# Layer 3: exponentials computed in wider batches, and the broadcast of the t row partly moved into the chosen branch

A Trainium2 kernel in raw Bass, reviewed for correctness before it was run.

## The reference

~~~python
import numpy as np
import jax
import jax.numpy as jnp
def _softmax(x, axis=-1):
    return jax.nn.softmax(x, axis=axis)
def _gelu(x):
    return jax.nn.gelu(x, approximate=True)
def _silu(x):
    return jax.nn.silu(x)
def _sigmoid(x):
    return jax.nn.sigmoid(x)
def _layernorm(x, axis=-1, eps=1e-05):
    m = jnp.mean(x, axis=axis, keepdims=True)
    v = jnp.var(x, axis=axis, keepdims=True)
    return (x - m) / jnp.sqrt(v + eps)
def _scatter_add(tgt, idx, src, axis=0):
    return tgt.at[idx].add(src)
def _segment_sum(src, seg, n):
    return jax.ops.segment_sum(src, seg, n)
kernel_name = 'mk_adj_preln_d4_adj_r2_5a9217'
def setup_inputs(seed: int=0):
    np.random.seed(seed)
    _w = jnp.asarray
    def _rec_inputs():
        import jax
        import jax.numpy as jnp
        _gk = jax.random.key(seed)
        x = 0.0002141 + 1 * jax.random.normal(jax.random.fold_in(_gk, 1), (2048, 128), jnp.float32)
        _a = jax.random.bernoulli(jax.random.fold_in(_gk, 2), 0.000976562, (2048, 2048))
        _af = _a.astype(jnp.float32)
        adj = _af
        return (x, adj)
    x, adj = _rec_inputs()
    def _L0_gnn_setup():
        import jax, jax.numpy as jnp
        import numpy as np
        N = 3072
        IN_F = 128
        OUT_F = 128
        H = 4
        OUT_PER_HEAD = OUT_F // H
        ALPHA = 0.2
        NEG_BIG = -9000000000000000.0
        key = jax.random.key(seed)
        k1, k2, k3, k4 = jax.random.split(key, 4)
        h_mat = jax.random.normal(k1, (N, IN_F), dtype=jnp.float32)
        adj = (jax.random.uniform(k2, (N, N)) < 0.05).astype(jnp.float32)
        weight = jax.random.normal(k3, (IN_F, H * OUT_PER_HEAD), dtype=jnp.float32) * (1.0 / np.sqrt(IN_F))
        att_weight = jax.random.normal(k4, (H, 2 * OUT_PER_HEAD), dtype=jnp.float32) * (1.0 / np.sqrt(OUT_PER_HEAD))
        return {'h_mat': h_mat, 'adj': adj, 'weight': weight, 'att_weight': att_weight}
    _L0_gnn_all = _L0_gnn_setup()
    _L0_gnn_in = {k: v for k, v in _L0_gnn_all.items() if k in ('weight', 'att_weight')}
    del _L0_gnn_all
    def _L1_gnn_setup():
        import jax, jax.numpy as jnp
        import numpy as np
        N, E, D = (4096, 4096, 128)
        key = jax.random.key(seed)
        k1, k2 = jax.random.split(key)
        X = jax.random.normal(k1, (N, D), dtype=jnp.float32)
        H = jax.random.uniform(k2, (N, E), dtype=jnp.float32)
        return {'X': X, 'H': H}
    _L1_gnn_all = _L1_gnn_setup()
    _L1_gnn_in = {k: v for k, v in _L1_gnn_all.items() if k in ()}
    del _L1_gnn_all
    def _L2_gnn_setup():
        import jax, jax.numpy as jnp
        import numpy as np
        N, C_IN, C_OUT, K = (4096, 128, 128, 3)
        key = jax.random.key(seed)
        k1, k2, k3 = jax.random.split(key, 3)
        x = jax.random.normal(k1, (N, C_IN), dtype=jnp.float32)
        L = jax.random.normal(k2, (N, N), dtype=jnp.float32) / np.sqrt(N).astype(np.float32)
        W = jax.random.normal(k3, (K, C_OUT, C_IN), dtype=jnp.float32) / np.sqrt(C_IN).astype(np.float32)
        return {'x': x, 'L': L, 'W': W}
    _L2_gnn_all = _L2_gnn_setup()
    _L2_gnn_in = {k: v for k, v in _L2_gnn_all.items() if k in ('W',)}
    del _L2_gnn_all
    def _L3_gnn_setup():
        import jax, jax.numpy as jnp
        import numpy as np
        N_NODE = 2048
        N_FEA_IN = 128
        N_FEA_OUT = 128
        key = jax.random.key(seed)
        k_x, k_a, k_w, k_att = jax.random.split(key, 4)
        stdv_w = 1.0 / np.sqrt(N_FEA_OUT)
        stdv_a = 1.0 / np.sqrt(2 * N_FEA_OUT)
        X = jax.random.normal(k_x, (N_NODE, N_FEA_IN), dtype=jnp.float32)
        A = jax.random.uniform(k_a, (N_NODE, N_NODE), dtype=jnp.float32)
        W = jax.random.uniform(k_w, (N_FEA_IN, N_FEA_OUT), minval=-stdv_w, maxval=stdv_w, dtype=jnp.float32)
        a = jax.random.uniform(k_att, (1, 2 * N_FEA_OUT), minval=-stdv_a, maxval=stdv_a, dtype=jnp.float32)
        return {'X': X, 'A': A, 'W': W, 'a': a}
    _L3_gnn_all = _L3_gnn_setup()
    _L3_gnn_in = {k: v for k, v in _L3_gnn_all.items() if k in ('W', 'a')}
    del _L3_gnn_all
    return {'x': x, 'adj': adj, 'L0_gnn_weight': _L0_gnn_in['weight'], 'L0_gnn_att_weight': _L0_gnn_in['att_weight'], 'L2_gnn_W': _L2_gnn_in['W'], 'L3_gnn_W': _L3_gnn_in['W'], 'L3_gnn_a': _L3_gnn_in['a']}
def reference(x, adj, L0_gnn_weight, L0_gnn_att_weight, L2_gnn_W, L3_gnn_W, L3_gnn_a):
    import jax
    import jax.numpy as jnp
    def _L0_gnn_ref(h_mat, adj, weight, att_weight):
        import jax, jax.numpy as jnp
        import numpy as np
        N = 3072
        IN_F = 128
        OUT_F = 128
        H = 4
        OUT_PER_HEAD = OUT_F // H
        ALPHA = 0.2
        NEG_BIG = -9000000000000000.0
        n = h_mat.shape[0]
        wh = jnp.matmul(h_mat, weight).reshape(n, H, OUT_PER_HEAD)
        a_src = att_weight[:, :OUT_PER_HEAD]
        a_dst = att_weight[:, OUT_PER_HEAD:]
        logit_parent = jnp.einsum('nhf,hf->nh', wh, a_src)
        logit_child = jnp.einsum('nhf,hf->nh', wh, a_dst)
        e = jax.nn.leaky_relu(logit_parent[:, None, :] + logit_child[None, :, :], ALPHA)
        att = jnp.where(adj[..., None] > 0, e, NEG_BIG)
        att = jax.nn.softmax(att, axis=1)
        h_prime = jnp.einsum('njh,jhf->nhf', att, wh)
        return h_prime.reshape(n, -1)
    def _L1_gnn_ref(X, H):
        import jax, jax.numpy as jnp
        import numpy as np
        N, E, D = (4096, 4096, 128)
        msg = jnp.matmul(H.T, X)
        inv_deg = 1.0 / H.sum(axis=0)
        inv_deg = jnp.where(jnp.isinf(inv_deg), 0.0, inv_deg)
        return msg * inv_deg[:, None]
    def _L2_gnn_ref(x, L, W):
        import jax, jax.numpy as jnp
        import numpy as np
        N, C_IN, C_OUT, K = (4096, 128, 128, 3)
        k = W.shape[0]
        T0 = x
        T1 = L @ x
        out = T0 @ W[0].T
        if k > 1:
            out = out + T1 @ W[1].T
        for j in range(2, k):
            T2 = 2.0 * (L @ T1) - T0
            out = out + T2 @ W[j].T
            T0, T1 = (T1, T2)
        return out
    def _L3_gnn_ref(X, A, W, a):
        import jax, jax.numpy as jnp
        import numpy as np
        N_NODE = 2048
        N_FEA_IN = 128
        N_FEA_OUT = 128
        XW = jnp.matmul(X, W)
        f = W.shape[1]
        s_col = jnp.matmul(XW, a[0, :f])
        s_row = jnp.matmul(XW, a[0, f:])
        Z1 = jax.nn.leaky_relu(s_row[:, None] + s_col[None, :], negative_slope=0.01)
        den = jnp.exp(Z1)
        num = jnp.matmul(A, den)
        att = jnp.where(num != 0, den / jnp.where(num != 0, num, 1.0), 0.0)
        H = jnp.matmul(A, jnp.matmul(att, XW))
        return H
    h = jnp.maximum(_layernorm(x, axis=-1), 0.0)
    x = x + _L0_gnn_ref(h, adj, L0_gnn_weight, L0_gnn_att_weight)
    h = jnp.maximum(_layernorm(x, axis=-1), 0.0)
    x = x + _L1_gnn_ref(h, adj)
    h = jnp.maximum(_layernorm(x, axis=-1), 0.0)
    x = x + _L2_gnn_ref(h, adj, L2_gnn_W)
    h = jnp.maximum(_layernorm(x, axis=-1), 0.0)
    x = x + _L3_gnn_ref(h, adj, L3_gnn_W, L3_gnn_a)
    return x
_drawn_inputs = setup_inputs
def setup_inputs(seed=0):
    import zlib
    import numpy as np
    out = dict(_drawn_inputs(seed))
    spreads = {}
    factors = {'L0_gnn_att_weight': 3.122}
    for name, (base, spread) in spreads.items():
        noise = np.random.default_rng([zlib.crc32(name.encode()), seed]).standard_normal(out[name].shape)
        drawn = base * np.exp(spread * noise) if base else spread * noise
        out[name] = jnp.asarray(drawn.astype(out[name].dtype))
    for name, factor in factors.items():
        out[name] = (out[name] * factor).astype(out[name].dtype)
    return out
~~~

## The kernel before

This version passed the check below.

Parts that the change does not touch are left out, as marked.

~~~python
import math
import concourse.bass as bass
from concourse import mybir
from contextlib import ExitStack
F32 = mybir.dt.float32
F32R = mybir.dt.float32r
I32 = mybir.dt.int32
BF16 = mybir.dt.bfloat16
ALU = mybir.AluOpType
ACT = mybir.ActivationFunctionType
AX_X = mybir.AxisListType.X
P = 128
N = 2048
T = N // P
D = 128
H = 4
F = D // H
F1 = F + 1
HALF = N // 2
HT = T // 2
GT = 4
NG = T // GT
BANK = 512
PW = 3 * D + 2
PC = 3 * D + 1
WC = H * F1 + H
CHUNKS = ((0, 5), (5, 10), (10, 16))
NC = len(CHUNKS)
EPS = 1e-5
TAYLOR = 11
HALVINGS = 3
TINY = 1.2e-38
KB = 1024
LOW = 1.25
def gnn_stack(nc, x, adj, w0, att0, w2, w3, a3, out):
    ctx = ExitStack()
    with ctx:
        def at(name, kb, shape, dt=F32):
            return nc.alloc_sbuf_tensor_at(name, shape, dt, offset=int((kb + LOW) * KB))
        def sem(name):
            return ctx.enter_context(nc.semaphore(name))
        A = at("A", 0, [P, T, N], BF16)
        ATr = at("ATr", 0, [P, T, HALF], F32R)
        AT = at("AT", 64, [P, T, N], BF16)
        X = at("X", 128, [P, T, D])
        WX = at("WX", 136, [P, T, WC])
        WH = WX[:, :, 0:H * F1].rearrange("p t (h f) -> p t h f", f=F1)
        B = 144.5
# ... lines 49 to 66 left out
        O = at("O", B + 57, [P, T, H, F1])
# ... lines 68 to 70 left out
        G = [at(f"G_{b}", B + 4 * b, [P, T, P], BF16) for b in range(2)]
# ... lines 72 to 107 left out
        XW = at("XW", 204, [P, T, D + 2])
        CR = XW[:, :, D:D + 2]
# ... lines 110 to 180 left out
        bank = [ctx.enter_context(nc.psum_tensor(f"bank{i}", [P, BANK], F32)) for i in range(8)]
# ... lines 182 to 195 left out
        proj_banks = sem("proj_banks")
        proj_ready = sem("proj_ready")
        wsum_bank = sem("wsum_bank")
        wsum_ready = sem("wsum_ready")
        logits_ready = sem("logits_ready")
        diag_ready = sem("diag_ready")
        bc_bank = sem("bc_bank")
        bc_copied = sem("bc_copied")
        at_bank = sem("at_bank")
        at_copied = sem("at_copied")
# ... lines 206 to 231 left out
        q3_ready = sem("q3_ready")
        exp3_ready = sem("exp3_ready")
        qt_ready = sem("qt_ready")
        w3_ready = sem("w3_ready")
# ... lines 236 to 285 left out
        CREDIT = {uv_free: 2, p_free: 2, oT_ready: 4, o_turned: 2, o_kept: 2, at_copied: 4, mm_copied: 2,
# ... lines 287 to 289 left out
        def apart(engine):
            engine.sem_inc(passed, 1)
        def choose(engine, layer, by_slots, over_all):
            first = layer == 0
# ... lines 294 to 339 left out
        def _(sp):
# ... lines 341 to 350 left out
            for q in range(NG):
                ts = slice(GT * q, GT * q + GT)
                sp.wait_ge(x_final, q + 1)
                sp.dma_start(outT[:, ts, :], X[:, ts, :]).then_inc(stored, 16)
            sp.wait_ge(stored, 16 * NG)
        @block.gpsimd
        def _(pool):
            for free, count in CREDIT.items():
                pool.sem_inc(free, count)
            nc.gpsimd.memset(ones[:, :], 1.0).then_inc(const_ready, 1)
            nc.gpsimd.memset(zeros[:, :], 0.0).then_inc(const_ready, 1)
# ... lines 362 to 369 left out
            def rstd_of(layer):
                for q in range(NG):
                    ts = slice(GT * q, GT * q + GT)
                    pool.wait_ge(var_ready, NG * layer + q + 1)
                    nc.gpsimd.tensor_tensor(rstd[:, ts], var[:, ts], power[:, ts], ALU.pow).then_inc(rstd_ready, 1)
            def diagonal(dst, col, n):
                if not isinstance(n, int) or n >= 2:
# ... lines 377 to 388 left out
            for q in range(4):
                ts = slice(4 * q, 4 * q + 4)
                nc.gpsimd.tensor_tensor(rest0[:, :, 0:H * F1].rearrange("p t (h f) -> p t h f", f=F1), WH[:, ts, :, :],
                                        vcol[:, ts, :].unsqueeze(3).to_broadcast([P, 4, H, F1]),
                                        ALU.mult).then_inc(pieces0_ready, 1)
                nc.gpsimd.tensor_copy(rest0[:, :, H * F1:WC], WX[:, ts, H * F1:WC]).then_inc(pieces0_ready, 1)
                count += 2
                pool.wait_ge(pieces0_ready, count)
                for k, (dst, x0, x1) in enumerate((
                        (whp[:, ts, 0, :], rest0[:, :, :], None),
                        (rest0[:, :, :], rest0[:, :, :], whp[:, ts, 0, :]),
                        (whp[:, ts, 1, :], rest0[:, :, :], None),
                        (whp[:, ts, 2, :], rest0[:, :, :], whp[:, ts, 1, :]))):
                    if x1 is None:
                        step = nc.gpsimd.tensor_copy(dst, x0)
# ... lines 404 to 408 left out
            def over_all():
                for n in range(16):
                    diagonal(diag[n % 2], c1col[:, n // 4, 4 * (n % 4):4 * (n % 4) + 4], n)
                pool.wait_ge(guard_ready, 5)
                pool.wait_ge(bc_copied, 16)
                with pool.Fori(0, 2) as g:
                    for e in range(2):
# ... lines 416 to 433 left out
                                        .to_broadcast([P, H, P]), ALU.mult).then_inc(rows_ready, 1)
            def by_slots():
                row_diagonals(0, 0)
                row_diagonals(1, 1)
                with pool.Fori(1, HT) as g:
                    for k in range(2):
                        row_diagonals(2 * g + k, k)
                pool.sem_inc(diag_ready, 48)
            choose(pool, 0, by_slots, over_all)
            def rstd_group(layer, q):
                ts = slice(GT * q, GT * q + GT)
                pool.wait_ge(var_ready, NG * layer + q + 1)
                nc.gpsimd.tensor_tensor(rstd[:, ts], var[:, ts], power[:, ts], ALU.pow).then_inc(rstd_ready, 1)
            def even_tile(t, done):
                pool.wait_ge(mm_bank, done)
                nc.gpsimd.tensor_copy(Ar[t % 4][:, :, :], AT[:, :, t * P:t * P + P]).then_inc(ar_even, 1)
            rstd_of(1)
            rstd_of(2)
            for t in range(0, T, 2):
                even_tile(t, T + max(0, t - 3))
            for t in range(0, T, 2):
                even_tile(t, 2 * T + t - 3)
                if t % 4 == 2 and t >= 6:
                    rstd_group(3, t // 4 - 1)
            def t_diagonal(q):
                pool.wait_ge(exp3_ready, q + 1)
                diagonal(diag3[q % 2], t3[:, slice(GT * q, GT * q + GT)], 48 + q)
            t_diagonal(0)
            t_diagonal(1)
            rstd_group(3, NG - 1)
            t_diagonal(2)
            t_diagonal(3)
            def over_all3():
                n0 = 52
                pool.wait_ge(logits_ready, 2)
                pool.wait_ge(qt_ready, NG)
                pool.wait_ge(bc_bank, n0)
                pool.wait_ge(bc_copied, n0)
                for k in range(8):
                    diagonal(diag3[k % 2], (c3, r3)[k // 4][:, 4 * (k % 4):4 * (k % 4) + 4], n0 + k)
                pool.wait_ge(bc_bank, n0 + 8)
                pool.wait_ge(bc_copied, n0 + 8)
                def z_step(jt, s=None):
                    for q in range(2):
                        if s is not None:
                            pool.wait_ge(lo_ready, 2 * s + q + 1)
                            if not isinstance(s, int):
                                apart(pool)
                        nc.gpsimd.tensor_tensor(zb[q][:, :, :],
                                                cB3[:, bass.ds(jt * P, P)].unsqueeze(1).to_broadcast([P, HT, P]),
                                                r3[:, HT * q:HT * q + HT].unsqueeze(2).to_broadcast([P, HT, P]),
                                                ALU.add).then_inc(z_ready, 1)
                def lo_step(s, jt, b):
                    for q in range(2):
                        pool.wait_ge(den_ready, 2 * s + q + 1)
                        qs = slice(HT * q, HT * q + HT)
                        nc.gpsimd.tensor_tensor(den_lo[b][:, qs, :], zb[q][:, :, :], den_hi[b][:, qs, :].bitcast(F32),
                                                ALU.subtract).then_inc(lo_ready, 1)
                    if isinstance(jt, int) and jt == T - 1:
# ... lines 493 to 520 left out
        def _(act):
# ... lines 522 to 549 left out
            def over_all():
                for n in range(16):
                    act.wait_ge(bc_bank, n + 1)
                    nc.scalar.copy(cB[n // 4][:, (n % 4) * BANK:(n % 4 + 1) * BANK], bank[4 + n % 2][:, :]).then_inc(bc_copied, 1)
                with act.Fori(0, 2) as g:
                    for e in range(2):
                        for half in range(2):
                            u = 4 * g + 2 * e + half
                            for k in range(4):
                                n = 16 + 4 * u + k
                                lo = HALF * half + BANK * (k % 2)
                                act.wait_ge(bc_bank, n + 1)
                                nc.scalar.copy((pmB, p2B)[k // 2][:, lo:lo + BANK], bank[4 + k % 2][:, :]).then_inc(bc_copied, 1)
                            act.wait_ge(bc_copied, 16 + 4 * u + 4)
                            act.wait_ge(cur_ready, 6 * g + 3 * e + 3)
                            hs = slice(HALF * half, HALF * half + HALF)
                            for jt in range(T):
                                act.wait_ge(uv_free, T * u + jt + 1)
# ... lines 568 to 589 left out
            def by_slots():
                rounds(act, slot_copies, previous_output)
                copy_output(T - 1)
                act.sem_inc(bc_copied, 48)
            choose(act, 0, by_slots, over_all)
            def products(dst, number, columns, turned=None, projected=None):
# ... lines 596 to 639 left out
            def projected2(q):
                for t in range(GT * q, GT * q + GT):
                    act.wait_ge(proj_banks, 4 + t + 1)
                    nc.scalar.copy(ys[:, t, :], bank[4 + t % 4][:, 0:3 * D]).then_inc(proj_ready, 1)
            def projected3(q):
                act.wait_ge(proj_banks, 4 + T + 2 * q + 1)
                nc.scalar.copy(XW[:, GT * q:GT * q + 3, :].rearrange("p t f -> p (t f)"), bank[4][:, 0:3 * (D + 2)])
                nc.scalar.copy(XW[:, GT * q + 3, :], bank[7][:, 0:D + 2]).then_inc(proj_ready, 1)
                act.wait_ge(proj_ready, 4 + T + q + 1)
                ts = slice(GT * q, GT * q + GT)
                nc.scalar.activation(q3[:, ts].unsqueeze(2), XW[:, ts, D:D + 1], ACT.Exp, scale=0.99).then_inc(q3_ready, 1)
                act.wait_ge(proj_banks, 4 + T + 2 * q + 2)
                js = slice(q * BANK, q * BANK + BANK)
                nc.scalar.activation(qB3[:, js], bank[5][:, :], ACT.Exp, scale=0.99).then_inc(qt_ready, 1)
            for q in range(NG):
# ... lines 655 to 663 left out
            for q in range(NG):
                act.wait_ge(bc_bank, 48 + q + 1)
                nc.scalar.copy(tB3[:, q * BANK:q * BANK + BANK], bank[6 - 4 * (q % 2)][:, :]).then_inc(bc_copied, 1)
            def broadcast_copies(n0):
                act.wait_ge(bc_copied, n0)
                for k in range(8):
                    act.wait_ge(bc_bank, n0 + k + 1)
                    nc.scalar.copy((cB3, rB3)[k // 4][:, (k % 4) * BANK:(k % 4 + 1) * BANK], bank[4 + k % 2][:, :]).then_inc(bc_copied, 1)
                act.wait_ge(bc_copied, n0 + 8)
            def over_all3():
                broadcast_copies(52)
# ... lines 675 to 733 left out
        def _(pe):
# ... lines 735 to 740 left out
            def broadcast(dg, n, b):
                pe.wait_ge(diag_ready, n + 1)
                if not isinstance(n, int) or n >= 2:
                    pe.wait_ge(bc_copied, n - 1)
                nc.tensor.matmul(bank[4 + b][:, :], ones[:, :], dg[b][:, :], start=True, stop=True).then_inc(bc_bank, 1)
            pe.wait_ge(const_ready, 7)
# ... lines 747 to 752 left out
            for t in range(T):
# ... lines 754 to 756 left out
                if t % 4 == 3:
                    last.then_inc(proj_banks, 1)
            pe.wait_ge(proj_ready, 4)
            for t in range(T):
                last = nc.tensor.matmul(bank[7][:, 0:H * F1], ones[:, :], WH[:, t, :, :].rearrange("p h f -> p (h f)"),
# ... lines 762 to 857 left out
            def by_slots():
# ... lines 859 to 861 left out
                rounds(pe, prepare, slot_output)
                pe.sem_inc(bc_bank, 48)
            choose(pe, 0, by_slots, over_all)
            def product(adjacency, pieces, number, columns, turn=None, project=None):
# ... lines 866 to 909 left out
                    last.then_inc(hT_banks, 1)
                return run
            def project2(q):
                pe.wait_ge(hT_ready, 4 + q + 1)
                for t in range(GT * q, GT * q + GT):
                    if t >= 4:
                        pe.wait_ge(proj_ready, 4 + t - 3)
                    k = t % GT
                    nc.tensor.matmul(bank[4 + t % 4][:, 0:3 * D], hTs[q % 2][:, P * k:P * k + P],
                                     W2[:, :, :].rearrange("p k o -> p (k o)"), start=True, stop=True).then_inc(proj_banks, 1)
            def project3(q):
                pe.wait_ge(hT_ready, 8 + q + 1)
                pe.wait_ge(proj_ready, 4 + T + q)
                for k in range(GT):
                    last = nc.tensor.matmul(bank[4 + 3 * (k // 3)][:, (D + 2) * (k % 3):(D + 2) * (k % 3) + D + 2],
                                            hTs3[q % 2][:, P * k:P * k + P], W3[:, :], start=True, stop=True)
                last.then_inc(proj_banks, 1)
                pe.wait_ge(qt_ready, q)
                nc.tensor.matmul(bank[5][:, :], a3B[:, 0, :], hTs3[q % 2][:, :], start=True, stop=True).then_inc(proj_banks, 1)
            product(A, pcs, 0, PC, turn_group(2, 1), project2)
            wide_product(pcs2, 1)
            pe.wait_ge(proj_ready, 4 + T)
            pe.wait_ge(w3_ready, 1)
            wide_product(pcs1, 2, turn_group(3, 2), project3)
            pe.wait_ge(proj_ready, 8 + T)
            pe.wait_ge(over_ready, 2)
            nc.tensor.matmul(bank[7][:, 0:1], ones[:, :], over3[:, :], start=True, stop=True).then_inc(over_bank, 1)
            for q in range(NG):
                pe.wait_ge(diag_ready, 48 + q + 1)
                if q >= 2:
                    pe.wait_ge(bc_copied, 48 + q - 1)
                nc.tensor.matmul(bank[6 - 4 * (q % 2)][:, :], ones[:, :], diag3[q % 2][:, :], start=True,
                                 stop=True).then_inc(bc_bank, 1)
            pe.wait_ge(qt_ready, NG)
            pe.wait_ge(bc_copied, 52)
            def over_all3():
                for k in range(8):
                    broadcast(diag3, 52 + k, k % 2)
                pe.wait_ge(bc_copied, 60)
                for c in range(4):
                    last = nc.tensor.matmul(bank[4 + c][:, :], zeros[:, :], zeros[:, 0:1].to_broadcast([P, BANK]),
                                            start=True, stop=False)
                def num_step(s, jt, b):
                    pe.wait_ge(lo_ready, 2 * s + 2)
                    pe.wait_ge(num_free, 2 * s + 2)
                    for kt in range(T):
                        if isinstance(s, int) and s % T == 0:
                            pe.wait_ge(atr_ready, s + kt + 1)
                        for part, den in enumerate((den_hi, den_lo)):
                            for c in range(2):
                                last = nc.tensor.matmul(bank[2 * b + c][:, :], den[b][:, kt, :],
                                                        ATr[:, kt, BANK * c:BANK * c + BANK],
                                                        start=kt == 0 and part == 0, stop=kt == T - 1 and part == 1)
                                if kt == T - 1 and part == 1:
                                    last.then_inc(num_bank, 1)
                def u_step(s, jt, b, half):
                    pe.wait_ge(xw_cur, s + 1)
                    for c in range(2):
                        pe.wait_ge(att_ready, 2 * s + c + 3)
                        last = nc.tensor.matmul(bank[4 + 2 * half + c][:, :], xwc[b][:, :], mx[c][:, :], start=False,
                                                stop=False)
                    last.then_inc(att_free, 1)
                steps(pe, num_step, u_step)
                for c in range(4):
# ... lines 974 to 999 left out
                pe.wait_ge(denc_ready, 3 * it + 3)
                pe.wait_ge(at3_ready, it + 3)
                pe.wait_ge(t_ready, 4 * it + c + 1)
                for k in range(4):
                    j0 = P * (4 * c + k)
                    for part in range(NC):
                        last = nc.tensor.matmul(bank[c][:, P * k:P * k + P], denc[b][:, part, j0:j0 + P],
                                                ATc3[b][:, part, :], start=part == 0, stop=part == NC - 1)
                last.then_inc(num3_bank, 1)
            def u3(it, b, c):
                pe.wait_ge(att3_ready, 4 * it + c + 9)
                if c == 0:
                    pe.wait_ge(un3_kept, it + 1)
                for k in range(4):
                    last = nc.tensor.matmul(bank[6 + b][:, 0:D], yc[b][c][:, P * k:P * k + P], XW[:, 4 * c + k, 0:D],
                                            start=c == 0 and k == 0, stop=c == 3 and k == 3)
                last.then_inc(att3_used, 1)
            def tile3(it, b):
                for c in range(4):
                    num3(it, b, c)
                    if within(it, -1):
                        u3(it - 1, 1 - b, c)
                if within(it, 2):
                    gather3(it + 2, b)
            def by_slots3():
                pe.wait_ge(rp_ready, 10)
                gather3(0, 0)
                gather3(1, 1)
                sweep(pe, tile3)
                for c in range(4):
                    u3(T - 1, 1, c)
            choose(pe, 3, by_slots3, over_all3)
            wide_product(pcs3, 3)
        @block.vector
        def _(dve):
            done = [0]
            def then(instruction):
                done[0] += 1
                instruction.then_inc(vec, 1)
                dve.wait_ge(vec, done[0])
            def counted(by_slots, over_all):
                before, after = done[0], []
                def run(part):
                    done[0] = before
                    part()
                    after.append(done[0])
                    if done[0] < after[0]:
                        dve.sem_inc(vec, after[0] - done[0])
                    done[0] = after[0]
                return lambda: run(by_slots), lambda: run(over_all)
            def group(q):
                return slice(GT * q, GT * q + GT)
            def moments(q):
                for t in range(GT * q, GT * q + GT):
                    last = nc.vector.bn_stats(stats[:, t, :], X[:, t, :])
                then(last)
                for t in range(GT * q, GT * q + GT):
                    last = nc.vector.bn_aggr(mv[:, t, :], stats[:, t, :])
                then(last)
                nc.vector.tensor_scalar(var[:, group(q)], mv[:, group(q), 1:2].rearrange("p t o -> p (t o)"), EPS, None,
                                        ALU.add).then_inc(var_ready, 1)
            def normal(layer, q, dst):
# ... lines 1062 to 1065 left out
                then(last)
                then(nc.vector.tensor_scalar(dst[:, group(q), :], dst[:, group(q), :], 0.0, None, ALU.max))
                dve.sem_inc(h_ready, 1)
            def split(src, dst, q, tmp):
                d = dst[:, group(q), :]
                then(nc.vector.tensor_copy(d[:, :, 0:D], src))
                then(nc.vector.tensor_tensor(tmp[:, :, :], src, d[:, :, 0:D], ALU.subtract))
                then(nc.vector.tensor_copy(d[:, :, D:2 * D], tmp[:, :, :]))
                then(nc.vector.tensor_tensor(d[:, :, 2 * D:3 * D], tmp[:, :, :], d[:, :, D:2 * D], ALU.subtract))
                dve.sem_inc(pieces_ready, 1)
            def split_wide(src, dst, q):
                hi = dst[:, group(q), 0:D]
                then(nc.vector.tensor_copy(hi, src))
                then(nc.vector.tensor_tensor(dst[:, group(q), D:2 * D], src, hi.bitcast(F32), ALU.subtract))
                dve.sem_inc(pieces_ready, 1)
            def join_wide(src, q, dst):
                then(nc.vector.tensor_tensor(dst[:, :, :], src[q % 2][:, :, D:2 * D], src[q % 2][:, :, 0:D], ALU.add))
                dve.sem_inc(acc_used, 1)
            def normal_group(layer, use, q, ring):
                dve.wait_ge(rstd_ready, NG * layer + q + 1)
# ... lines 1086 to 1092 left out
                then(nc.vector.tensor_scalar(h[:, :, :], h[:, :, :], 0.0, None, ALU.max))
                dve.sem_inc(h_ready, 1)
            def join(src, number, q, dst):
                a = src[q % 2]
                then(nc.vector.tensor_tensor(dst[:, :, :], a[:, :, 2 * D:3 * D], a[:, :, D:2 * D], ALU.add))
                then(nc.vector.tensor_tensor(dst[:, :, :], dst[:, :, :], a[:, :, 0:D], ALU.add))
                dve.sem_inc(acc_used, 1)
            dve.wait_ge(x_loaded, 16)
            for q in range(NG):
# ... lines 1102 to 1112 left out
            for q in range(4):
                dve.wait_ge(proj_banks, q + 1)
                nc.vector.tensor_copy(WH[:, 4 * q:4 * q + 4, :, 0:F],
                                      bank[4 + q][:, :].rearrange("p (t h f) -> p t h f", t=4, h=H)).then_inc(proj_ready, 1)
            dve.wait_ge(proj_ready, 4)
            pr = h0[:, :, :].rearrange("p t (h f) -> p t h f", h=H)
            for k, col in enumerate((pcol, ccol)):
# ... lines 1120 to 1122 left out
            then(nc.vector.tensor_copy(c1col[:, :, :].rearrange("p h t -> p t h"), ccol[:, :, :]))
            dve.sem_inc(logits_ready, 1)
            dve.wait_ge(wsum_bank, 1)
            nc.vector.tensor_copy(wsum[:, :, :].rearrange("p h f -> p (h f)"), bank[7][:, 0:H * F1]).then_inc(wsum_ready, 1)
# ... lines 1127 to 1145 left out
            then(nc.vector.tensor_tensor(WX[:, :, H * F1:WC], ccol[:, :, :], Cs, ALU.subtract))
            dve.sem_inc(guard_ready, 1)
            for it in range(T):
                for grp in range(2):
# ... lines 1150 to 1164 left out
            then(nc.vector.tensor_tensor(over[:, :], over[:, :], spread[:, H:H + 1], ALU.max))
            dve.sem_inc(over_ready, 1)
            nc.vector.tensor_copy(slotb[:, :, :], slots[:, :, :]).then_inc(choice, 1)
            dve.wait_ge(over_bank, 1)
# ... lines 1169 to 1182 left out
            def over_all():
                dve.wait_ge(exp0_ready, 3)
                then(nc.vector.tensor_scalar(cmin[:, :], cmin[:, :], 1.0, None, ALU.subtract))
                for h in range(H):
                    dve.wait_ge(bc_copied, 4 * h + 4)
                    then(nc.vector.tensor_scalar(cB[h][:, :], cB[h][:, :], cmin[:, h:h + 1], None, ALU.subtract))
                for it in range(T):
# ... lines 1190 to 1207 left out
                with dve.Fori(0, 2) as g:
                    for e in range(2):
                        for half in range(2):
                            u = 4 * g + 2 * e + half
                            for jt in range(T):
# ... lines 1213 to 1220 left out
                                dve.wait_ge(p_ready, n + 1)
                                dve.sem_inc(uv_free, 1)
                            dve.wait_ge(o_turned, u + 3)
                            nc.vector.tensor_copy(O[:, HT * half:HT * half + HT, bass.ds(2 * g + e, 1), :].rearrange("p t o f -> p t (o f)"),
# ... lines 1225 to 1258 left out
            for q in range(NG):
                dve.wait_ge(rstd_ready, NG + q + 1)
                nc.vector.scalar_tensor_tensor(var[:, group(q)].unsqueeze(2), mv[:, group(q), 0:1], -1.0,
                                               rstd[:, group(q)].unsqueeze(2), ALU.mult, ALU.mult).then_inc(shift_ready, 1)
                dve.sem_inc(h_ready, 1)
            for q in range(NG):
                dve.wait_ge(h1_ready, q + 1)
                split(h1[:, group(q), :], pcs, q, rest)
            def layer1(q):
                dve.wait_ge(mm_copied, GT * q + GT + 2)
                gq = group(q)
                dg = accs[q % 2][:, :, 3 * D:PC].rearrange("p t o -> p (t o)")
                then(nc.vector.tensor_scalar(inv[:, gq], dg, 0.0, None, ALU.is_equal))
# ... lines 1272 to 1281 left out
            def first_pieces(q):
                dve.wait_ge(proj_ready, 4 + GT * q + GT)
                split_wide(ys[:, group(q), 2 * D:3 * D], pcs2, q)
            for q in range(NG):
                layer1(q)
# ... lines 1287 to 1290 left out
            for q in range(NG):
                dve.wait_ge(mm_copied, T + GT * q + GT + 2)
                join_wide(accs, q, sg)
                then(nc.vector.scalar_tensor_tensor(sg[:, :, :], sg[:, :, :], 2.0, ys[:, group(q), D:2 * D], ALU.mult,
                                                    ALU.add))
                split_wide(sg[:, :, :], pcs1, q)
            def layer2(q):
                dve.wait_ge(mm_copied, 2 * T + GT * q + GT + 2)
                join_wide(accs2, q, sg3)
                then(nc.vector.tensor_tensor(sg3[:, :, :], sg3[:, :, :], ys[:, group(q), 0:D], ALU.add))
                then(nc.vector.tensor_tensor(X[:, group(q), :], X[:, group(q), :], sg3[:, :, :], ALU.add))
                moments(q)
                normal_group(3, 2, q, h3)
            def one_hot3(it, b):
                dve.wait_ge(g3_used, it + 1)
                if not isinstance(it, int):
                    apart(dve)
                nc.vector.tensor_tensor(G3[b][:, :, :], iota[:, :].unsqueeze(1).to_broadcast([P, T, P]),
                                        slotb[:, bass.ds(it, 1), :].rearrange("p o j -> p (o j)").unsqueeze(2)
                                        .to_broadcast([P, T, P]), ALU.is_equal).then_inc(g3_ready, 1)
            one_hot3(0, 0)
            one_hot3(1, 1)
            nc.vector.memset(Eb[:, :, :], 0.0).then_inc(rp_ready, 1)
            nc.vector.tensor_copy(last3[:, :, 0:1], zeros[:, 0:NC].unsqueeze(2)).then_inc(rp_ready, 1)
            nc.vector.tensor_copy(last3[:, :, 1:2], ident[:, P - 1:P].to_broadcast([P, NC]).unsqueeze(2)).then_inc(rp_ready, 1)
            dve.wait_ge(rp_ready, 3)
            nc.vector.tensor_scalar(Eb[:, :, P - 1:P], mk[:, :].unsqueeze(2), 1.0, None, ALU.add).then_inc(rp_ready, 1)
            def exponentials(q):
                dve.wait_ge(proj_ready, 4 + T + q + 1)
                ts = group(q)
                part = 1.0 / (1 << HALVINGS)
                for k, f in enumerate((1.0, 0.01, -0.99)):
                    last = nc.vector.tensor_scalar(x3[:, ts, k:k + 1], XW[:, ts, D + 1:D + 2], f * part, None, ALU.mult)
                then(last)
                then(nc.vector.tensor_scalar(e3[:, ts, :], x3[:, ts, :], 1.0 / math.factorial(TAYLOR), None, ALU.mult))
                for n in range(TAYLOR - 1, 0, -1):
                    then(nc.vector.scalar_tensor_tensor(e3[:, ts, :], e3[:, ts, :], 1.0 / math.factorial(n), x3[:, ts, :],
                                                        ALU.add, ALU.mult))
                then(nc.vector.tensor_scalar(e3[:, ts, :], e3[:, ts, :], 1.0, None, ALU.add))
                for _ in range(HALVINGS):
                    then(nc.vector.tensor_tensor(e3[:, ts, :], e3[:, ts, :], e3[:, ts, :], ALU.mult))
                dve.sem_inc(exp3_ready, 1)
            layer2(0)
            layer2(1)
            exponentials(0)
            layer2(2)
            exponentials(1)
            layer2(3)
            exponentials(2)
            dve.wait_ge(proj_ready, 4 + T + NG)
            then(nc.vector.tensor_tensor(cr2[:, :, :], CR, CR, ALU.mult))
            then(nc.vector.tensor_reduce(over3[:, :], cr2[:, :, :].rearrange("p t k -> p (t k)"), AX_X, ALU.max))
            nc.vector.tensor_scalar(over3[:, :], over3[:, :], 100.0, over[:, 0:1], ALU.is_gt, ALU.max).then_inc(over_ready, 1)
            for col, k in ((c3, 0), (r3, 1)):
                nc.vector.tensor_copy(col[:, :].unsqueeze(2), CR[:, :, k:k + 1])
            nc.vector.tensor_scalar(c3s[:, :].unsqueeze(2), CR[:, :, 0:1], 0.01, None, ALU.mult).then_inc(logits_ready, 1)
            exponentials(3)
            dve.wait_ge(over_bank, 2)
            nc.vector.tensor_scalar(dense3[:, :], bank[7][:, 0:1], 0.0, None, ALU.is_gt).then_inc(choice, 1)
            nc.vector.tensor_tensor(um3[:, :].unsqueeze(2), ul3[:, :, 0:1], mk[:, :].unsqueeze(2), ALU.mult).then_inc(rp_ready, 1)
            nc.vector.tensor_copy(rp[:, :, :, 0], ul3[:, :, :]).then_inc(rp_ready, 1)
            dve.wait_ge(rp_ready, 6)
            nc.vector.tensor_tensor(rest2[:, :, :], ul3[:, :, :], rp[:, :, :, 0], ALU.subtract).then_inc(rp_ready, 1)
            dve.wait_ge(rp_ready, 7)
            nc.vector.tensor_copy(rp[:, :, :, 1], rest2[:, :, :]).then_inc(rp_ready, 1)
            dve.wait_ge(rp_ready, 8)
            nc.vector.tensor_tensor(rest2[:, :, :], rest2[:, :, :], rp[:, :, :, 1], ALU.subtract).then_inc(rp_ready, 1)
            dve.wait_ge(rp_ready, 9)
            nc.vector.tensor_copy(rp[:, :, :, 2], rest2[:, :, :]).then_inc(rp_ready, 1)
            def over_all3():
                def narrow(half, tiles):
                    for kt in tiles:
                        nc.vector.tensor_copy(ATr[:, kt, :], AT[:, kt, HALF * half:HALF * half + HALF]).then_inc(atr_ready, 1)
                narrow(0, range(T))
                def leaky_step(s, jt, b):
                    for q in range(2):
                        dve.wait_ge(z_ready, 2 * s + q + 1)
                        nc.vector.scalar_tensor_tensor(zb[q][:, :, :], zb[q][:, :, :], 0.01, zb[q][:, :, :], ALU.mult,
                                                       ALU.max).then_inc(leaky_ready, 1)
                def rec_step(s, jt, b, half):
                    dve.wait_ge(att_free, s + 2)
                    for c in range(2):
                        dve.wait_ge(num_bank, 2 * s + c + 5)
                        nc.vector.tensor_scalar(mx[c][:, :], bank[2 * b + c][:, :], TINY, None, ALU.max).then_inc(rec_seq, 1)
                        dve.wait_ge(dT_ready, 2 * s + c + 1)
                        nc.vector.tensor_tensor(dT[c][:, :], dT[c][:, :], dv[c][:, :], ALU.max).then_inc(dmax, 1)
                        dve.wait_ge(dmax, 2 * s + c + 1)
# ... lines 1378 to 1387 left out
                for q in range(NG - 1):
                    split_wide(Un[:, group(q), :], pcs3, q)
            def edges3(it, b):
                dve.wait_ge(g3_used, it + 3)
# ... lines 1392 to 1401 left out
                dve.wait_ge(rc_seq, 3 * it + 3)
                dve.sem_inc(e3_copied, 1)
            def den3(it, b, c):
                dve.wait_ge(rc_seq, 3 * it + 3)
# ... lines 1406 to 1428 left out
            def tile3(it, b):
                if within(it, 2):
                    one_hot3(it + 2, b)
                for c in range(4):
# ... lines 1433 to 1442 left out
                    if not within(it, 1) and c < NG - 1:
                        if c == 0:
                            dve.wait_ge(un3_kept, GT * (NG - 1) + 2)
                        split_wide(Un[:, group(c), :], pcs3, c)
                refine(it, b, 3)
            def by_slots3():
# ... lines 1449 to 1452 left out
                for c in range(NC):
                    den3(0, 0, c)
                dve.wait_ge(bc_copied, 52)
                own3(0, 0)
                edges3(1, 1)
                sweep(dve, tile3)
                dve.wait_ge(un3_kept, T + 2)
            choose(dve, 3, *counted(by_slots3, over_all3))
            split_wide(Un[:, group(NG - 1), :], pcs3, NG - 1)
            for q in range(NG):
                dve.wait_ge(mm_copied, 3 * T + GT * q + GT + 2)
                join_wide(accs3, q, s3)
                nc.vector.tensor_tensor(X[:, group(q), :], X[:, group(q), :], s3[:, :, :], ALU.add).then_inc(x_final, 1)
                dve.wait_ge(x_final, q + 1)
_INS = ["x", "adj", "L0_gnn_weight", "L0_gnn_att_weight", "L2_gnn_W", "L3_gnn_W", "L3_gnn_a"]
def kernel(**inputs):
# ... lines 1469 to 1474 left out
    for name in _INS:
        a = np.ascontiguousarray(inputs[name])
        arrays[f"in_{name}"] = a
        args.append(nc.dram_tensor(f"in_{name}", a.shape, mb.dt.from_np(a.dtype), kind="ExternalInput").ap())
    args.append(nc.dram_tensor("out_0", (N, D), mb.dt.float32, kind="ExternalOutput").ap())
# ... lines 1480 to 1483 left out
~~~

## The change

The change shortens the serial stretch before the layer 3 branch. The Vector engine finishes all four `layer2` groups first, computes the exponentials of three groups in one batch, and publishes the branch decision before the last group's exponentials. The Tensor engine broadcasts the first two quarters of the t row before the branch. It does the other two inside the branch, between the first gathers on the slot path, so that those gathers no longer wait for all four copies.

~~~diff
--- before.py
+++ after.py
@@ -457,13 +457,11 @@
                     rstd_group(3, t // 4 - 1)
             def t_diagonal(q):
                 pool.wait_ge(exp3_ready, q + 1)
                 diagonal(diag3[q % 2], t3[:, slice(GT * q, GT * q + GT)], 48 + q)
-            t_diagonal(0)
-            t_diagonal(1)
             rstd_group(3, NG - 1)
-            t_diagonal(2)
-            t_diagonal(3)
+            for q in range(NG):
+                t_diagonal(q)
             def over_all3():
                 n0 = 52
                 pool.wait_ge(logits_ready, 2)
                 pool.wait_ge(qt_ready, NG)
@@ -933,17 +931,21 @@
             wide_product(pcs1, 2, turn_group(3, 2), project3)
             pe.wait_ge(proj_ready, 8 + T)
             pe.wait_ge(over_ready, 2)
             nc.tensor.matmul(bank[7][:, 0:1], ones[:, :], over3[:, :], start=True, stop=True).then_inc(over_bank, 1)
-            for q in range(NG):
+            def t_row(q):
                 pe.wait_ge(diag_ready, 48 + q + 1)
                 if q >= 2:
                     pe.wait_ge(bc_copied, 48 + q - 1)
                 nc.tensor.matmul(bank[6 - 4 * (q % 2)][:, :], ones[:, :], diag3[q % 2][:, :], start=True,
                                  stop=True).then_inc(bc_bank, 1)
+            t_row(0)
+            t_row(1)
             pe.wait_ge(qt_ready, NG)
-            pe.wait_ge(bc_copied, 52)
             def over_all3():
+                t_row(2)
+                t_row(3)
+                pe.wait_ge(bc_copied, 52)
                 for k in range(8):
                     broadcast(diag3, 52 + k, k % 2)
                 pe.wait_ge(bc_copied, 60)
                 for c in range(4):
@@ -1023,9 +1025,12 @@
                     gather3(it + 2, b)
             def by_slots3():
                 pe.wait_ge(rp_ready, 10)
                 gather3(0, 0)
+                t_row(2)
                 gather3(1, 1)
+                t_row(3)
+                pe.wait_ge(bc_copied, 52)
                 sweep(pe, tile3)
                 for c in range(4):
                     u3(T - 1, 1, c)
             choose(pe, 3, by_slots3, over_all3)
@@ -1314,40 +1319,40 @@
             nc.vector.tensor_copy(last3[:, :, 0:1], zeros[:, 0:NC].unsqueeze(2)).then_inc(rp_ready, 1)
             nc.vector.tensor_copy(last3[:, :, 1:2], ident[:, P - 1:P].to_broadcast([P, NC]).unsqueeze(2)).then_inc(rp_ready, 1)
             dve.wait_ge(rp_ready, 3)
             nc.vector.tensor_scalar(Eb[:, :, P - 1:P], mk[:, :].unsqueeze(2), 1.0, None, ALU.add).then_inc(rp_ready, 1)
-            def exponentials(q):
-                dve.wait_ge(proj_ready, 4 + T + q + 1)
-                ts = group(q)
+            def scaled(q0, q1):
+                dve.wait_ge(proj_ready, 4 + T + q1)
+                ts = slice(GT * q0, GT * q1)
                 part = 1.0 / (1 << HALVINGS)
                 for k, f in enumerate((1.0, 0.01, -0.99)):
                     last = nc.vector.tensor_scalar(x3[:, ts, k:k + 1], XW[:, ts, D + 1:D + 2], f * part, None, ALU.mult)
                 then(last)
+            def exponentials(q0, q1):
+                ts = slice(GT * q0, GT * q1)
                 then(nc.vector.tensor_scalar(e3[:, ts, :], x3[:, ts, :], 1.0 / math.factorial(TAYLOR), None, ALU.mult))
                 for n in range(TAYLOR - 1, 0, -1):
                     then(nc.vector.scalar_tensor_tensor(e3[:, ts, :], e3[:, ts, :], 1.0 / math.factorial(n), x3[:, ts, :],
                                                         ALU.add, ALU.mult))
                 then(nc.vector.tensor_scalar(e3[:, ts, :], e3[:, ts, :], 1.0, None, ALU.add))
                 for _ in range(HALVINGS):
                     then(nc.vector.tensor_tensor(e3[:, ts, :], e3[:, ts, :], e3[:, ts, :], ALU.mult))
-                dve.sem_inc(exp3_ready, 1)
-            layer2(0)
-            layer2(1)
-            exponentials(0)
-            layer2(2)
-            exponentials(1)
-            layer2(3)
-            exponentials(2)
+                dve.sem_inc(exp3_ready, q1 - q0)
+            for q in range(NG):
+                layer2(q)
+            scaled(0, NG - 1)
+            exponentials(0, NG - 1)
             dve.wait_ge(proj_ready, 4 + T + NG)
             then(nc.vector.tensor_tensor(cr2[:, :, :], CR, CR, ALU.mult))
             then(nc.vector.tensor_reduce(over3[:, :], cr2[:, :, :].rearrange("p t k -> p (t k)"), AX_X, ALU.max))
             nc.vector.tensor_scalar(over3[:, :], over3[:, :], 100.0, over[:, 0:1], ALU.is_gt, ALU.max).then_inc(over_ready, 1)
             for col, k in ((c3, 0), (r3, 1)):
                 nc.vector.tensor_copy(col[:, :].unsqueeze(2), CR[:, :, k:k + 1])
             nc.vector.tensor_scalar(c3s[:, :].unsqueeze(2), CR[:, :, 0:1], 0.01, None, ALU.mult).then_inc(logits_ready, 1)
-            exponentials(3)
+            scaled(NG - 1, NG)
             dve.wait_ge(over_bank, 2)
             nc.vector.tensor_scalar(dense3[:, :], bank[7][:, 0:1], 0.0, None, ALU.is_gt).then_inc(choice, 1)
+            exponentials(NG - 1, NG)
             nc.vector.tensor_tensor(um3[:, :].unsqueeze(2), ul3[:, :, 0:1], mk[:, :].unsqueeze(2), ALU.mult).then_inc(rp_ready, 1)
             nc.vector.tensor_copy(rp[:, :, :, 0], ul3[:, :, :]).then_inc(rp_ready, 1)
             dve.wait_ge(rp_ready, 6)
             nc.vector.tensor_tensor(rest2[:, :, :], ul3[:, :, :], rp[:, :, :, 0], ALU.subtract).then_inc(rp_ready, 1)
~~~

## The check

The check is the build for the chip, then a run in the instruction-level simulator with its race detector on. The run must end, and the outputs must be finite and agree with the reference within bounds. The ways it can end:

A. it passes
B. a data race: two accesses to the same memory (SBUF, PSUM or DRAM) that nothing orders, a PSUM bank conflict among them
C. a semaphore race: a wait that different increments can meet, or an increment or clear that is not ordered with a wait and can change what the wait sees
D. deadlock or hang: instructions wait on each other for ever, whether the build finds the cycle, the simulator stops, or the run times out
E. NaN or inf turns up in an output or on the way
F. wrong values: finite, but they differ from the reference by more than the check allows
G. a read of memory that was never written or still holds another tile's data, or an access out of bounds
H. the build refuses the kernel: no space, an operand or instruction that the hardware rules do not allow, or a check of the builder such as low-precision accumulation
I. the chip stops the program with an error

## The review, before the run

**Deadlock through the new order.** `layer2(3)` needs `rstd_group(3, NG - 1)`. `exp3_ready` now first rises after `layer2(3)`, so Pool must do that rstd group before any `t_diagonal`, and the diff moves it there.

With n = 48 + q, `diagonal` reuses a buffer two calls later, so its hidden wait should be `bc_bank` >= n - 1. Calls q = 2 and 3 then need 49 and 50, which `t_row(0)` and `t_row(1)` supply before PE's `choose`.

ACT waits for `bc_bank` 51 and 52 before its own `choose`, and PE now supplies them after its own. PE therefore must not need ACT's branch in between:
- The decision comes from DVE after `over_bank` 2, which PE posts before `t_row(0)`.
- `rp_ready` 10 needs only DVE, and DVE needs ACT only up to `proj_ready` 4 + T + 4, which ACT posts before its tB3 loop.
- `gather3(0, 0)` and `gather3(1, 1)` sit in hidden lines. The waits `at3_ready, it + 3` and `g3_used, it + 3` imply two credits, so the first two gathers need no copy by ACT.

DVE's `dve.wait_ge(bc_copied, 52)` follows `den3(0, 0, c)`, and PE reaches `t_row(3)` without `own3`. No cycle appears, unless `choose` holds an all-engine rendezvous, and nothing shown suggests one.

**PSUM banks.** `t_row` uses banks 6 and 2. `num3` uses 0 to 3 and `u3` uses 6 and 7, which leaves 4 and 5 for the gathers. `t_row(2)` waits for `bc_copied` 49 and `t_row(3)` for 50, so ACT has read the earlier contents. `pe.wait_ge(bc_copied, 52)` stands before `sweep`, so neither `num3` on bank 2 nor `u3` on bank 6 can overtake ACT's copies. Banks 4, 5 and 7 are released by `proj_ready` 8 + T, `qt_ready` NG and the decision wait. The Trainium skill's page "PSUM — Partial Sum Buffer" has a starting matmul clear its whole bank's bits. No group is open in banks 2 or 6 at that time.

**diag3 and tB3, the place of least trust.** Formerly `edges3(0, 0)` and `den3(0, 0, c)` came after all four tB3 copies, through PE's wait before the gather. By the printed lines they may now overlap PE's reads of `diag3` and ACT's writes of tB3 quarters 2 and 3, unless a hidden wait orders them. That would be a race if `denc` shares bytes with `diag3`, and those addresses are hidden.

The dense branch gives evidence against it. There DVE's `narrow` fills `ATr`, 64 KB from offset 0, with no wait, while PE still broadcasts from `diag3`, so `diag3` should lie outside that region. Two `denc` buffers, probably 24 KB each, fit naturally inside it. tB3 stays live through the sweep, so it should not share space with sweep buffers.

**h3 ring.** `layer2(2)` used to follow `exponentials(0)`, which waited for projection 0 and so ordered reuse of `h3[0]`. That incidental order is gone. `normal_group` takes a `use` argument with no visible use, and its seven hidden lines have room for a ring wait on the turn count. Layer 2 uses the same helper. Probably safe.

**exp3_ready.** The increments are 3 then 1, total 4, from DVE alone, each after the `then` wait of the last squaring. Pool waits for 1 to 4 in order. The last batch writes tiles 12 to 15 while Pool may read tiles 0 to 11, which are disjoint.

**x3, e3 and XW.** `scaled(0, 3)` waits for 4 + T + 3 and `scaled(3, 4)` for 4 + T + 4, for every tile at least the threshold of before. `then(last)` orders x3 before e3. The page "VectorE: DVE Perf Modes" of the Trainium skill calls for that semaphore between dependent instructions on one engine. Shapes become [P, 12, 3] inside arrays already indexed over T, and the arithmetic per element is unchanged.

**dense3.** It is now written before the last e3 batch. Only an overlap of the two could hurt, and a [P, 1] decision tile kept live across the branch is unlikely to share space. The `choice` count is unchanged, and `rp` is still built after every exponential.

**Dense branch.** Rows 2 and 3, then `bc_copied` 52, precede the eight further broadcasts, so the counts from 52 to 60 hold. `counted` recomputes the `vec` totals.

Chances: A 77, B 10, C 2, D 5, E 1, F 2, G 1, H 1, I 1.

Forecast: A

## The result

The version passed the check. It also gave the right result on a Trainium2 chip.

## An earlier try

An earlier version of this change deadlocked:

~~~text
DeadlockException: Deadlock detected!
simulate(): machine quiescent with 5 timeline(s) still parked — deadlock:
  core 0 I-10386: parked on SemWait { wait: SyncWait { sync_type: semaphore, id: 109, ant_name: Some("rstd_ready"), wait_mode: sem_ge_imm, wait_value: Some(16), wait_reg: None }, receive_overhead_ns: 11 }
  core 0 I-2060: parked on SemWait { wait: SyncWait { sync_type: semaphore, id: 110, ant_name: Some("hT_banks"), wait_mode: sem_ge_imm, wait_value: Some(12), wait_reg: None }, receive_overhead_ns: 4 }
  core 0 I-261: parked on SemWait { wait: SyncWait { sync_type: semaphore, id: 201, ant_name: Some("x_final"), wait_mode: sem_ge_imm, wait_value: Some(1), wait_reg: None }, receive_overhead_ns: 0 }
  core 0 I-6373: parked on SemWait { wait: SyncWait { sync_type: semaphore, id: 107, ant_name: Some("h_ready"), wait_mode: sem_ge_imm, wait_value: Some(16), wait_reg: None }, receive_overhead_ns: 12 }
  core 0 I-683: parked on SemWait { wait: SyncWait { sync_type: semaphore, id: 151, ant_name: Some("exp3_ready"), wait_mode: sem_ge_imm, wait_value: Some(1), wait_reg: None }, receive_overhead_ns: 8 }
  Core 0: DVE waits for PL, PL waits for DVE.
[cut]
~~~

From that version to this one:

~~~diff
--- before.py
+++ after.py
@@ -452,23 +452,21 @@
             for t in range(0, T, 2):
                 even_tile(t, T + max(0, t - 3))
             for t in range(0, T, 2):
                 even_tile(t, 2 * T + t - 3)
                 if t % 4 == 2 and t >= 6:
                     rstd_group(3, t // 4 - 1)
             def t_diagonal(q):
                 pool.wait_ge(exp3_ready, q + 1)
                 diagonal(diag3[q % 2], t3[:, slice(GT * q, GT * q + GT)], 48 + q)
-            t_diagonal(0)
-            t_diagonal(1)
             rstd_group(3, NG - 1)
-            t_diagonal(2)
-            t_diagonal(3)
+            for q in range(NG):
+                t_diagonal(q)
             def over_all3():
                 n0 = 52
                 pool.wait_ge(logits_ready, 2)
                 pool.wait_ge(qt_ready, NG)
                 pool.wait_ge(bc_bank, n0)
                 pool.wait_ge(bc_copied, n0)
                 for k in range(8):
                     diagonal(diag3[k % 2], (c3, r3)[k // 4][:, 4 * (k % 4):4 * (k % 4) + 4], n0 + k)
                 pool.wait_ge(bc_bank, n0 + 8)
~~~

## Which parts matter

Each of these was run through the same check:

- the change without its part at lines 943 to 1028 (from `pe.wait_ge(qt_ready, NG)`) of the kernel before: deadlocked ("DeadlockException: Deadlock detected! / simulate(): machine quiescent with 10 timeline(s) still parked — deadlock: /   core 0 I-10795: parked on SemWait { wait: SyncWait { sync_type: semaphore, id: 144, ant_name: Some("g3_used"), wait_mode: sem_ge_imm, wait_value: Some(3), wait_reg: None }, receive_overhead_ns: 11 }")

## Why

**Pool's order against the Vector engine.** The earlier try decides this one. There Pool still ran `t_diagonal(0)` and `t_diagonal(1)` ahead of `rstd_group(3, NG - 1)`, while the Vector engine ran every `layer2(q)` ahead of `exponentials(0, NG - 1)`. Pool's first stop was `pool.wait_ge(exp3_ready, q + 1)` with value 1. The Vector engine's stop was `dve.wait_ge(rstd_ready, NG * layer + q + 1)`, which is 16 for layer 3, group 3.

Each release stood behind the other wait. The sixteenth `rstd_ready` comes from `rstd_group(3, NG - 1)`, after Pool's stop. The first `exp3_ready` comes from `dve.sem_inc(exp3_ready, q1 - q0)`, after `layer2(3)`. The tool names the pair: "DVE waits for PL, PL waits for DVE."

The loop on Pool gives groups 0, 1 and 2 at t = 6, 10 and 14, so only group 3 depended on the tail. The shown difference only moves `rstd_group(3, NG - 1)` above the four `t_diagonal(q)` calls, and that version passes. In the kernel before, `exponentials(0)` and `exponentials(1)` preceded `layer2(3)`, so the old Pool order was sound with the old Vector order.

**Four rows on either path.** ACT's loop waits for `bc_bank` 49 to 52 and raises `bc_copied` to 52. PE issues rows 0 and 1 before `choose`, and rows 2 and 3 in both `over_all3` and `by_slots3`. Without the part from `pe.wait_ge(qt_ready, NG)`, `t_row` is defined but at least rows 2 and 3 are never issued, while the old `pe.wait_ge(bc_copied, 52)` stays before the branch. The count cannot reach 52, so PE cannot reach its gathers.

The excerpt shows a wait for `g3_used` at 3. In the printed code only `edges3(0, 0)` or `one_hot3(2, 0)` waits for that value, both on the Vector engine's slot path. This run shows that the rows are needed. It does not test their placement among the gathers.

**Rows 2 and 3 after the decision.** The Vector engine now runs `exponentials(NG - 1, NG)` after `dve.wait_ge(over_bank, 2)`, and Pool's fourth diagonal needs `exp3_ready` 4 from it. PE posts `over_bank` before `t_row(0)`, so nothing turns back. Posting it after a fourth row would close a cycle (not run).

ACT copies the four rows before `over_all3` is defined and entered, so `gather3(0, 0)` and `gather3(1, 1)`, which PE issues before row 3, must need nothing that ACT does later. The passing run shows that for the path taken.

**Banks and buffers.** Rows 2 and 3 write banks 6 and 2, each after `pe.wait_ge(bc_copied, 48 + q - 1)`, which means that ACT has copied the row two earlier. `pe.wait_ge(bc_copied, 52)` before `sweep` keeps `num3` off bank 2 and `u3` off bank 6 until the last copies are done.

The h3 ring, and any overlap of early slot work with `diag3` and `tB3`, depend on lines and addresses left out. The clean race detector vouches for what was executed.

**What is not settled.** The one wait shown places the run with the part left out on the slot path, as far as the printed code tells. No run shown is known to have entered `over_all3`, so the new row order there rests on counting alone. The saving in time is not shown either.

## On a chip

This version also gave the right result on a Trainium2 chip, so for that run nothing is left open about values. The Trainium skill's page "PSUM — Partial Sum Buffer" says that the chip does not arbitrate two engines in one bank and quadrant, so the order around banks 2 and 6 must hold under any timing; one run does not show that. Nothing shown says whether the dense branch ran on the chip.

## The review in hindsight

The forecast was right. The step that decided it was "Pool must do that rstd group before any `t_diagonal`, and the diff moves it there", and the earlier try deadlocked on exactly that pair of waits. The review also saw that ACT waits for `bc_bank` 51 and 52 before its own `choose`, and checked PE's path for a need of ACT in between.

One argument was weaker than it read. Under "The dense branch gives evidence against it", the review took the kernel before's use of `ATr` beside `diag3` as a sign that their addresses differ. As evidence from a passing check, that needs the check to have entered the dense branch. The run with the part left out was parked on a wait found on the slot path, so the earlier pass may say nothing about `over_all3`. The conclusion about `diag3` on the slot path is now supported by the race detector instead.

## What to carry to other kernels

When work is batched so that a semaphore rises later on one engine, list every engine that waits for it and see what each still owes behind that wait. Here Pool owed the last rstd group, and the unmoved order deadlocked. When counted steps move into the arms of a branch, count the increments on each arm against waits that stand before the branch on other engines, and find out which arm the check really takes.
